# A change to a kernel

A Trainium2 kernel in raw Bass. Each change is traced through the code before it is run; then its result is given, and at the end why.

## The inputs

From the reference program:

~~~python
kernel_name = 'mk_cond_resid_d2_seqx_r2_6278c0'
_drawn_inputs = setup_inputs
def setup_inputs(seed: int=0):
    np.random.seed(seed)
    _w = jnp.asarray
    def _rec_inputs():
        import jax
        import jax.numpy as jnp
        _rk = jax.random.key(seed)
        x = -7.109e-05 + 0.9999 * jax.random.normal(jax.random.fold_in(_rk, 1), (32, 128, 2048), jnp.float32)
        _lenS = 128 - jax.random.randint(jax.random.fold_in(_rk, 7), (32,), 0, max(1, 128 // 4) + 1, jnp.int32)
        _lenS2 = 128 - jax.random.randint(jax.random.fold_in(_rk, 8), (32,), 0, max(1, 128 // 4) + 1, jnp.int32)
        itok_B_0_15 = jax.random.randint(jax.random.fold_in(_rk, 11), (32,), 0, 16, jnp.int32)
        itok_B_3_7 = jax.random.randint(jax.random.fold_in(_rk, 12), (32,), 3, 8, jnp.int32)
        return (x, itok_B_0_15, itok_B_3_7)
    x, itok_B_0_15, itok_B_3_7 = _rec_inputs()
    def _L0_cond_setup():
        import jax, jax.numpy as jnp
        import numpy as np
        B, C, T = (64, 128, 2048)
        S, D = (16, 128)
        key = jax.random.key(seed)
        k1, k2, k3 = jax.random.split(key, 3)
        x = jax.random.normal(k1, (B, C, T), dtype=jnp.float32)
        condition = jax.random.randint(k2, (B,), 0, S, dtype=jnp.int64)
        bound = float(np.sqrt(6.0 / C))
        weights = jax.random.uniform(k3, (S, C, D), dtype=jnp.float32, minval=-bound, maxval=bound)
        return {'x': x, 'condition': condition, 'weights': weights}
    _L0_cond_all = _L0_cond_setup()
    _L0_cond_in = {k: v for k, v in _L0_cond_all.items() if k in ('weights',)}
    del _L0_cond_all
    def _L1_cond_setup():
        import jax, jax.numpy as jnp
        import numpy as np
        MAX_LORAS, OUT, IN = (8, 2048, 2048)
        B, S = (4, 1024)
        key = jax.random.key(seed)
        k1, k2, k3 = jax.random.split(key, 3)
        x = jax.random.normal(k1, (B, S, IN), dtype=jnp.float32)
        weight = jax.random.normal(k2, (MAX_LORAS, OUT, IN), dtype=jnp.float32) * 0.02
        adapter_ids = jax.random.randint(k3, (B,), 0, MAX_LORAS, dtype=jnp.int32)
        return {'x': x, 'weight': weight, 'adapter_ids': adapter_ids}
    _L1_cond_all = _L1_cond_setup()
    _L1_cond_in = {k: v for k, v in _L1_cond_all.items() if k in ('weight',)}
    del _L1_cond_all
    return {'x': x, 'itok_B_0_15': itok_B_0_15, 'itok_B_3_7': itok_B_3_7, 'L0_cond_weights': _L0_cond_in['weights'], 'L1_cond_weight': _L1_cond_in['weight']}
def setup_inputs(seed=0):
    import zlib
    import numpy as np
    out = dict(_drawn_inputs(seed))
    spreads = {}
    factors = {}
    for name, (base, spread) in spreads.items():
        noise = np.random.default_rng([zlib.crc32(name.encode()), seed]).standard_normal(out[name].shape)
        drawn = base * np.exp(spread * noise) if base else spread * noise
        out[name] = jnp.asarray(drawn.astype(out[name].dtype))
    for name, factor in factors.items():
        out[name] = (out[name] * factor).astype(out[name].dtype)
    return out
~~~

## The kernel

This version passes the check below. Lines that stand in the diff are not repeated here, as marked.

~~~python
from contextlib import ExitStack
import concourse.bass as bass
from concourse import mybir
F32 = mybir.dt.float32
F32R = mybir.dt.float32r
I32 = mybir.dt.int32
ALU = mybir.AluOpType
COPY = mybir.ActivationFunctionType.Copy
AX_X = mybir.AxisListType.X
ds = bass.ds
P = 128
B = 32
T = 2048
NC = 512
CHUNKS = T // NC
STEPS = CHUNKS * B
KB = T // P
SQ = 32
QUAD = P // SQ
# ... lines 20 to 27 stand in the diff
DMA = 16
def build(nc, x, cond, adapter, w0, w1, out):
    ctx = ExitStack()
    with ctx:
        def sb(name, shape, dt=F32):
            return ctx.enter_context(nc.sbuf_tensor(name, shape, dt))
        def ps(name, shape):
# ... lines 35 to 75 stand in the diff
        sort_mm = sem("sort_mm")
        group_tables = sem("group_tables")
        step_tables = sem("step_tables")
        w_loaded = [sem(f"w_loaded{s}") for s in range(2)]
        w_diag = sem("w_diag")
        w_half_turned = sem("w_half_turned")
# ... lines 82 to 98 stand in the diff
            return eng.value_load(tab[row:row + 1, ds(t, 1)], min_val=0, max_val=most)
        def of_group(eng, row, q, most):
            return eng.value_load(group_tab[row:row + 1, ds(q, 1)], min_val=0, max_val=most)
        def count_groups(eng):
            return by_step(eng, GROUP, STEPS - 1, MAXQ - 1) + 1
        @block.sync
        def _(sp):
            sp.dma_start(ids_row[:], adapter.partition_broadcast(P)).then_inc(ids_loaded, DMA)
            sp.dma_start(cond_i[:], cond.rearrange("(b o) -> b o", o=1)).then_inc(ids_loaded, DMA)
            sp.wait_ge(group_tables, 1)
            rows = w1.rearrange("e o i -> (e o) i")
            def load_group(q):
                row = of_group(sp, ROW, q, rows.shape[0] - NC)
                chunk = rows[ds(row, NC), :].rearrange("(a p) i -> p a i", p=SQ)
                for m in range(PIECES):
# ... lines 114 to 120 stand in the diff
            sp.wait_ge(step_tables, 1)
            with sp.Fori(1, count_groups(sp)) as q:
# ... lines 123 to 195 stand in the diff
                        act.wait_ge(w_half_turned, m + 1)
                    else:
                        act.wait_ge(w_turned, m + 3)
# ... lines 199 to 252 stand in the diff
        def _(dve):
            done = [0]
            def link(instruction):
                done[0] += 1
                instruction.then_inc(sort_step, 1)
# ... lines 258 to 264 stand in the diff
            done[0] += 2
# ... lines 266 to 276 stand in the diff
            dve.wait_ge(ids_loaded, 2 * DMA)
            link(nc.vector.scalar_tensor_tensor(
# ... lines 279 to 285 stand in the diff
            nc.vector.tensor_scalar(not_before, key_row, col("key"), None, ALU.is_ge).then_inc(sort_step, 1)
            done[0] += 3
            dve.wait_ge(sort_step, done[0])
            nc.vector.tensor_scalar(before_group, key_row, col("group_key"), None, ALU.is_lt).then_inc(sort_step, 1)
            nc.vector.reduce_sum(col("rank"), before, AX_X).then_inc(sort_step, 1)
            done[0] += 2
            dve.wait_ge(sort_step, done[0])
            link(nc.vector.reduce_sum(col("start"), before_group, AX_X))
            link(nc.vector.tensor_tensor(col("first"), col("rank"), col("start"), ALU.is_equal))
            assert done[0] == RANKED
            nc.vector.tensor_scalar(at_step, counting, col("rank"), None, ALU.is_equal).then_inc(sort_step, 1)
# ... lines 297 to 303 stand in the diff
                                                in1=col("row"), op0=ALU.mult, op1=ALU.add))
# ... lines 305 to 340 stand in the diff
                    at = m * KP * NC + h * HALF
                    dve.wait_ge(w_rounded, 2 * m + h + 1)
                    last = nc.vector.tensor_tensor(w_low[:, at:at + HALF], w_turn[:, h * HALF:(h + 1) * HALF],
# ... lines 344 to 369 stand in the diff
            pe.wait_ge(sort_step, RANKED)
            nc.tensor.matmul(group_ps, not_before, col("first"), start=True, stop=True).then_inc(sort_mm, 1)
            pe.wait_ge(sort_step, GROUPED)
# ... lines 373 to 418 stand in the diff
def kernel(**inputs):
    import numpy as np
    import concourse.bacc as bacc
    from concourse.bass_utils import run_bass_kernel_spmd
    nc = bacc.Bacc("TRN2", target_bir_lowering=False, num_devices=1, dynamic_dma_scratch_size=1024)
    arrays, args = {}, []
    for name in _INS:
        a = np.ascontiguousarray(inputs[name])
        arrays[f"in_{name}"] = a
        args.append(nc.dram_tensor(f"in_{name}", a.shape, mybir.dt.from_np(a.dtype), kind="ExternalInput").ap())
    args.append(nc.dram_tensor("out", (B, P, T), F32, kind="ExternalOutput").ap())
    build(nc, *args)
    r = run_bass_kernel_spmd(nc, [arrays], core_ids=[0])
    return r.results[0]["out"]
~~~

## The check

Each version is built for the chip and then run in the instruction-level simulator with its race detector on. The run must end, and the outputs must be finite and agree with the reference within bounds. A version can fail by a data race, a semaphore race, a deadlock, NaN or inf, wrong values, a read of memory that it has not written, or a refusal by the build. The simulator fills memory that was never written with NaN and refuses most reads of bytes that still belong to an earlier tile.

## Change 1, to the kernel above

~~~diff
--- before.py
+++ after.py
@@ -20,8 +20,8 @@
 PIECES = 4
 KP = KB // PIECES
 PF = SQ * KP
+XF = T // QUAD
 OA = NC // SQ
-TURN = 6
 WBUF = KB * NC
 HALF = KP * NC // 2
 MAXQ = 32
@@ -35,41 +35,43 @@
             return ctx.enter_context(nc.psum_tensor(name, shape, F32))
         def sem(name):
             return ctx.enter_context(nc.semaphore(name))
-        y_dram = nc.dram_tensor("y_scratch", (B, P, T), F32, kind="Internal").ap()
         w_high = sb("w_high", [P, 2 * WBUF], F32R)
         w_low = sb("w_low", [P, 2 * WBUF], F32R)
         w_nat = [sb(f"w_nat{s}", [P, OA * PF]) for s in range(2)]
         w_turn = sb("w_turn", [P, KP * NC])
-        y_high = [sb(f"y_high{s}", [P, KB * P], F32R) for s in range(2)]
-        y_low = [sb(f"y_low{s}", [P, KB * P], F32R) for s in range(2)]
-        seq = [sb(f"seq{s}", [P, T]) for s in range(2)]
-        y_raw = sb("y_raw", [P, KB * P])
-        ring = [*seq, y_raw]
-        a0 = [sb(f"a0_{s}", [P, P]) for s in range(2)]
+        x_nat = sb("x_nat", [P, QUAD * XF])
+        x_turn = sb("x_turn", [P, KB * P])
+        x_high = [sb(f"x_high{s}", [P, KB * P], F32R) for s in range(2)]
+        x_low = [sb(f"x_low{s}", [P, KB * P], F32R) for s in range(2)]
+        z_raw = sb("z_raw", [P, NC])
+        z_high = sb("z_high", [P, NC], F32R)
+        z_low = sb("z_low", [P, NC], F32R)
+        a_full = sb("a_full", [P, P])
+        a_high = sb("a_high", [P, P], F32R)
+        a_low = sb("a_low", [P, P], F32R)
         out_sb = [sb(f"out_sb{s}", [P, NC]) for s in range(2)]
-        ident_zero = sb("ident_zero", [P, (2 * CHUNKS - 1) * P])
-        ident = ident_zero[:, (CHUNKS - 1) * P:CHUNKS * P]
+        ident = sb("ident", [P, P])
         chunk_seq, counting, key_row, not_before, at_step, own, before, before_group, hot = (
-            y_raw[:, i * P:(i + 1) * P] for i in range(9))
+            x_turn[:, i * P:(i + 1) * P] for i in range(9))
         by_group = hot[:, 0:2 * MAXQ]
         part_i = sb("part_i", [P, 1], I32)
         seq_i = sb("seq_i", [P, 1], I32)
         quad_i = sb("quad_i", [P, 1], I32)
         ids_row = sb("ids_row", [P, B], I32)
         cond_i = sb("cond_i", [B, 1], I32)
-        cols = sb("cols", [P, 16])
+        cols = sb("cols", [P, 15])
         COLS = ["seq", "cond", "result", "group", "first_row", "first_eye", "one",
-                "quad", "key", "group_key", "rank", "start", "first", "row", "eye", "group2"]
+                "quad", "key", "group_key", "rank", "start", "first", "row", "next_group"]
         def col(first, last=None):
             return cols[:, COLS.index(first):COLS.index(last or first) + 1]
         SEQ, COND, RESULT, GROUP = range(4)
-        step_tab = sb("step_tab", [4, STEPS], I32)
-        buffer_tab = sb("buffer_tab", [4, STEPS], I32)
-        ROW, EYE, FREE = range(3)
+        step_tab = sb("step_tab", [4, STEPS + 2], I32)
+        buffer_tab = sb("buffer_tab", [4, STEPS + 2], I32)
+        ROW, EYE, FIRST = range(3)
         group_tab = sb("group_tab", [3, 2 * MAXQ + 2], I32)
-        y_ps = ps("y_ps", [P, KB * P])
-        out_ps = [ps(f"out_ps{s}", [P, NC]) for s in range(2)]
-        group_ps, group_tab_ps, step_ps = out_ps[1][:, 0:1], out_ps[1][0:3, P:P + 2 * MAXQ], out_ps[0][0:4, 0:STEPS]
+        z_ps = [ps(f"z_ps{s}", [P, NC]) for s in range(2)]
+        out_ps = ps("out_ps", [P, NC])
+        group_ps, group_tab_ps, step_ps = z_ps[1][:, 0:1], z_ps[1][0:3, P:P + 2 * MAXQ], z_ps[0][0:4, 0:STEPS]
         ids_loaded = sem("ids_loaded")
         consts_made = sem("consts_made")
         sort_step = sem("sort_step")
@@ -82,17 +84,19 @@
         w_turned = sem("w_turned")
         w_rounded = sem("w_rounded")
         w_ready = sem("w_ready")
-        seq_loaded = [sem(f"seq_loaded{s}") for s in range(2)]
-        y_loaded = [sem(f"y_loaded{r}") for r in range(3)]
-        a_loaded = [sem(f"a_loaded{s}") for s in range(2)]
+        x_loaded = sem("x_loaded")
+        x_turned = sem("x_turned")
+        x_high_made = sem("x_high_made")
+        x_split = sem("x_split")
+        a_loaded = sem("a_loaded")
         a_ready = sem("a_ready")
-        y_made = sem("y_made")
-        y_high_made = sem("y_high_made")
-        y_raw_made = sem("y_raw_made")
-        y_split = sem("y_split")
-        y_stored = sem("y_stored")
+        a_high_made = sem("a_high_made")
+        a_split = sem("a_split")
         gemm_done = sem("gemm_done")
-        out_free = sem("out_free")
+        z_copied = sem("z_copied")
+        z_split = sem("z_split")
+        out_made = sem("out_made")
+        out_copied = sem("out_copied")
         out_stored = [sem(f"out_stored{s}") for s in range(2)]
         block = ctx.enter_context(nc.Block())
         def by_step(eng, row, t, most, tab=step_tab):
@@ -114,7 +118,7 @@
                     s = m % 2
                     sp.wait_ge(w_turned, q * PIECES + m + 1)
                     for b in range(QUAD):
-                        i0 = (m * QUAD + b) * PF
+                        i0 = b * (T // QUAD) + m * PF
                         sp.dma_start(w_nat[s][b * SQ:(b + 1) * SQ, :].rearrange("p (a f) -> p a f", f=PF),
                                      chunk[:, :, i0:i0 + PF]).then_inc(w_loaded[s], DMA)
             load_group(0)
@@ -123,73 +127,85 @@
                 load_group(q)
         @block.gpsimd
         def _(pool):
-            nc.gpsimd.memset(ident_zero[:], 0.0).then_inc(consts_made, 1)
+            nc.gpsimd.memset(ident[:], 0.0).then_inc(consts_made, 1)
             nc.gpsimd.iota(chunk_seq.rearrange("p (c b) -> p c b", b=B), [[256, CHUNKS], [1, B]], channel_multiplier=0,
                            allow_small_or_imprecise_dtypes=True).then_inc(consts_made, 1)
             nc.gpsimd.iota(counting, [[1, P]], channel_multiplier=0,
                            allow_small_or_imprecise_dtypes=True).then_inc(consts_made, 1)
             nc.gpsimd.iota(part_i[:], [[0, 1]], channel_multiplier=1).then_inc(consts_made, 1)
             pool.wait_ge(consts_made, 1)
-            nc.gpsimd.affine_select(out=ident, in_=ident, compare_op=ALU.not_equal, fill=1.0, base=0,
+            nc.gpsimd.affine_select(out=ident[:], in_=ident[:], compare_op=ALU.not_equal, fill=1.0, base=0,
                                     pattern=[[-1, P]], channel_multiplier=1).then_inc(consts_made, 1)
             pool.wait_ge(consts_made, 5)
-            def first_weights(p, s):
-                pool.wait_ge(a_loaded[s], (p + 1) * DMA)
-                nc.gpsimd.tensor_tensor(a0[s][:], a0[s][:], ident, ALU.add).then_inc(a_ready, 1)
-            def low_part(t, s, raw):
-                pool.wait_ge(y_high_made, t + 1)
-                nc.gpsimd.tensor_tensor(y_low[s][:], raw, y_high[s][:], ALU.subtract).then_inc(y_split, 1)
-            def low_part_0(t, s):
-                pool.wait_ge(y_raw_made, t + 1)
-                low_part(t, s, y_raw[:])
-            first_weights(0, 0)
-            with pool.Fori(0, B // 2 - 1) as p:
-                first_weights(p, 1)
-                low_part_0(2 * p, 0)
-                first_weights(p + 1, 0)
-                low_part_0(2 * p + 1, 1)
-            first_weights(B // 2 - 1, 1)
-            low_part_0(B - 2, 0)
-            low_part_0(B - 1, 1)
-            with pool.Fori(0, (STEPS - B) // TURN) as k:
-                for d in range(TURN):
-                    low_part(k * TURN + (B + d), d % 2, ring[d % 3][:])
+            def x_rest(t, s):
+                pool.wait_ge(x_high_made, t + 1)
+                nc.gpsimd.tensor_tensor(x_low[s][:], x_turn[:], x_high[s][:], ALU.subtract).then_inc(x_split, 1)
+            def z_rest(t):
+                pool.wait_ge(z_copied, 2 * t + 2)
+                nc.gpsimd.tensor_tensor(z_low[:], z_raw[:], z_high[:], ALU.subtract).then_inc(z_split, 1)
+            def a_parts(t):
+                pool.wait_ge(a_loaded, (t + 1) * DMA)
+                nc.gpsimd.tensor_tensor(a_full[:], a_full[:], ident[:], ALU.add).then_inc(a_ready, 1)
+                pool.wait_ge(a_high_made, t + 1)
+                nc.gpsimd.tensor_tensor(a_low[:], a_full[:], a_high[:], ALU.subtract).then_inc(a_split, 1)
+            x_rest(0, 0)
+            x_rest(1, 1)
+            a_parts(0)
+            with pool.Fori(0, STEPS // 2 - 1) as p:
+                for s in (1, 0):
+                    t = 2 * p + (2 - s)
+                    z_rest(t - 1)
+                    x_rest(t + 1, 1 - s)
+                    a_parts(t)
+            z_rest(STEPS - 2)
+            a_parts(STEPS - 1)
+            z_rest(STEPS - 1)
         @block.scalar
         def _(act):
-            act.sem_inc(out_free, 2)
-            def load_x(p, s):
-                b = by_step(act, SEQ, 2 * p + s, B - 1)
-                c = by_step(act, COND, 2 * p + s, w0.shape[0] - 1)
-                act.dma_start(seq[s][:], x[ds(b, 1), :, :].rearrange("o c t -> (o c) t")).then_inc(seq_loaded[s], DMA)
-                act.dma_start(a0[s][:], w0[ds(c, 1), :, :].rearrange("o c d -> (o c) d")).then_inc(a_loaded[s], DMA)
-            def load_y(t, r):
+            act.sem_inc(out_copied, 1)
+            def load_x(t):
                 b = by_step(act, SEQ, t, B - 1)
-                act.dma_start(ring[r][:], y_dram[ds(b, 1), :, :].rearrange("o p n -> (o p) n")).then_inc(y_loaded[r], DMA)
-            def take_y(t, s, first=False):
-                act.wait_ge(y_made, t + 1)
-                if not first:
-                    act.wait_ge(gemm_done, t)
-                nc.scalar.activation(y_high[s][:], y_ps[:], COPY).then_inc(y_high_made, 1)
-                if not first:
-                    act.wait_ge(y_stored, t * DMA)
-                    act.wait_ge(y_split, t)
-                nc.scalar.activation(y_raw[:], y_ps[:], COPY).then_inc(y_raw_made, 1)
-                b = by_step(act, SEQ, t, B - 1)
-                act.wait_ge(y_raw_made, t + 1)
-                act.dma_start(y_dram[ds(b, 1), :, :].rearrange("o p n -> (o p) n"), y_raw[:]).then_inc(y_stored, DMA)
-            def take_result(p, s, first=False):
-                t = 2 * p + s
+                for j in range(QUAD):
+                    act.dma_start(x_nat[j * SQ:(j + 1) * SQ, :].rearrange("p (a f) -> p a f", a=QUAD),
+                                  x[ds(b, 1), :, j * XF:(j + 1) * XF].rearrange("o (a p) f -> p (o a) f", p=SQ))\
+                        .then_inc(x_loaded, DMA)
+            def load_a(t):
+                c = by_step(act, COND, t, w0.shape[0] - 1)
+                act.dma_start(a_full[:], w0[ds(c, 1), :, :].rearrange("o c d -> (o c) d")).then_inc(a_loaded, DMA)
+            def take_x(t, s):
+                act.wait_ge(x_turned, t + 1)
+                nc.scalar.activation(x_high[s][:], x_turn[:], COPY).then_inc(x_high_made, 1)
+            def take_z(t, s):
+                act.wait_ge(gemm_done, t + 2)
+                nc.scalar.activation(z_raw[:], z_ps[s][:], COPY).then_inc(z_copied, 1)
+                nc.scalar.activation(z_high[:], z_ps[s][:], COPY).then_inc(z_copied, 1)
+            def take_out(t, s, stored):
                 at = by_step(act, RESULT, t, B * P * T - NC)
-                if not first:
-                    act.wait_ge(out_stored[s], p * DMA)
-                act.wait_ge(gemm_done, t + 2)
-                nc.scalar.activation(out_sb[s][:], out_ps[s][:], COPY).then_inc(out_free, 1)
-                act.wait_ge(out_free, t + 3)
+                if stored is not None:
+                    act.wait_ge(out_stored[s], stored * DMA)
+                act.wait_ge(out_made, t + 1)
+                nc.scalar.activation(out_sb[s][:], out_ps[:], COPY).then_inc(out_copied, 1)
+                act.wait_ge(out_copied, t + 2)
                 act.dma_start(bass.AP(out.tensor, at, [[T, P], [1, NC]]), out_sb[s][:]).then_inc(out_stored[s], DMA)
+            def take_a(t):
+                act.wait_ge(a_ready, t + 1)
+                nc.scalar.activation(a_high[:], a_full[:], COPY).then_inc(a_high_made, 1)
+            def beside(t, s, stored, more=True):
+                take_z(t - 1, 1 - s)
+                act.wait_ge(a_split, t)
+                load_a(t)
+                if more:
+                    take_x(t + 1, 1 - s)
+                    load_x(t + 2)
+                take_out(t - 1, 1 - s, stored)
+                take_a(t)
+            act.wait_ge(consts_made, 1)
+            nc.scalar.activation(out_sb[0][:, 0:1], ident[:, 0:1], COPY)
             act.wait_ge(step_tables, 1)
-            load_x(0, 0)
-            act.wait_ge(w_loaded[0], QUAD * DMA)
-            load_x(0, 1)
+            load_x(0)
+            load_a(0)
+            take_x(0, 0)
+            load_x(1)
             for m in range(PIECES):
                 for h in range(2):
                     if h == 0:
@@ -199,54 +215,17 @@
                     at = m * KP * NC + h * HALF
                     nc.scalar.activation(w_high[:, at:at + HALF], w_turn[:, h * HALF:(h + 1) * HALF], COPY)\
                         .then_inc(w_rounded, 1)
-                if m == 0:
-                    act.wait_ge(y_made, 1)
-                    load_x(1, 0)
-                    take_y(0, 0, first=True)
-            act.wait_ge(y_made, 2)
-            load_x(1, 1)
-            take_y(1, 1)
-            take_result(0, 0, first=True)
-            act.wait_ge(y_made, 3)
-            load_x(2, 0)
-            take_y(2, 0)
-            take_result(0, 1, first=True)
-            with act.Fori(1, B // 2 - 2) as p:
-                act.wait_ge(y_made, 2 * p + 2)
-                load_x(p + 1, 1)
-                take_y(2 * p + 1, 1)
-                take_result(p, 0)
-                act.wait_ge(y_made, 2 * p + 3)
-                load_x(p + 2, 0)
-                take_y(2 * p + 2, 0)
-                take_result(p, 1)
-            p = B // 2 - 2
-            act.wait_ge(y_made, B - 2)
-            load_x(p + 1, 1)
-            take_y(B - 3, 1)
-            take_result(p, 0)
-            for t in (B - 3, B - 2):
-                act.wait_ge(y_made, t + 2)
-                load_y(t + 3, (t + 3) % B)
-                take_y(t + 1, (t + 1) % 2)
-                take_result(t // 2, t % 2)
-            act.wait_ge(y_stored, B * DMA)
-            def later_step(k, d, load=True):
-                t = k * TURN + (B + d)
-                act.wait_ge(y_loaded[d % 3], (k * (TURN // 3) + (d // 3 + 1)) * DMA)
-                act.wait_ge(gemm_done, t)
-                nc.scalar.activation(y_high[d % 2][:], ring[d % 3][:], COPY).then_inc(y_high_made, 1)
-                if load:
-                    act.wait_ge(y_split, t)
-                    load_y(t + 2, (d + 2) % 3)
-                take_result(k * (TURN // 2) + (B + d - 1) // 2, (d + 1) % 2)
-            turns = (STEPS - B) // TURN
-            with act.Fori(0, turns - 1) as k:
-                for d in range(TURN):
-                    later_step(k, d)
-            for d in range(TURN):
-                later_step(turns - 1, d, load=d < TURN - 2)
-            take_result(STEPS // 2 - 1, 1)
+            take_x(1, 1)
+            load_x(2)
+            take_a(0)
+            beside(1, 1, None)
+            beside(2, 0, None)
+            with act.Fori(1, STEPS // 2 - 1) as p:
+                beside(2 * p + 1, 1, p)
+                beside(2 * p + 2, 0, p)
+            beside(STEPS - 1, 1, STEPS // 2 - 1, more=False)
+            take_z(STEPS - 1, 1)
+            take_out(STEPS - 1, 1, STEPS // 2 - 1)
             for s in range(2):
                 act.wait_ge(out_stored[s], STEPS // 2 * DMA)
         @block.vector
@@ -258,7 +237,8 @@
                 dve.wait_ge(sort_step, done[0])
             dve.sem_inc(w_turned, 2)
             nc.vector.memset(cols[:], 0.0).then_inc(sort_step, 1)
-            done[0] = 1
+            nc.vector.memset(step_tab[:], 0).then_inc(sort_step, 1)
+            done[0] = 2
             dve.wait_ge(consts_made, 5)
             nc.vector.tensor_scalar(seq_i[:], part_i[:], B - 1, None, ALU.bitwise_and).then_inc(sort_step, 1)
             nc.vector.tensor_scalar(quad_i[:], part_i[:], P - B, None, ALU.bitwise_and).then_inc(sort_step, 1)
@@ -266,11 +246,9 @@
             dve.wait_ge(sort_step, done[0])
             nc.vector.tensor_copy(col("seq"), seq_i[:]).then_inc(sort_step, 1)
             nc.vector.tensor_copy(col("quad"), quad_i[:]).then_inc(sort_step, 1)
-            nc.vector.tensor_scalar(col("eye"), quad_i[:], -float(P // B), float((CHUNKS - 1) * P), ALU.mult,
-                                    ALU.add).then_inc(sort_step, 1)
             nc.vector.tensor_scalar(col("result"), quad_i[:], float(NC // B), None, ALU.mult).then_inc(sort_step, 1)
             nc.vector.memset(col("one"), 1.0).then_inc(sort_step, 1)
-            done[0] += 5
+            done[0] += 4
             dve.wait_ge(sort_step, done[0])
             link(nc.vector.scalar_tensor_tensor(out=col("result"), in0=col("seq"), scalar=float(P * T),
                                                 in1=col("result"), op0=ALU.mult, op1=ALU.add))
@@ -279,7 +257,7 @@
                 out=key_row.rearrange("p (c b) -> p c b", b=B),
                 in0=ids_row[:].unsqueeze(1).to_broadcast([P, CHUNKS, B]), scalar=float(B),
                 in1=chunk_seq.rearrange("p (c b) -> p c b", b=B), op0=ALU.mult, op1=ALU.add))
-            link(nc.vector.tensor_tensor(own, key_row, ident, ALU.mult))
+            link(nc.vector.tensor_tensor(own, key_row, ident[:], ALU.mult))
             link(nc.vector.reduce_sum(col("key"), own, AX_X))
             nc.vector.tensor_scalar(before, key_row, col("key"), None, ALU.is_lt).then_inc(sort_step, 1)
             nc.vector.tensor_tensor(col("group_key"), col("key"), col("seq"), ALU.subtract).then_inc(sort_step, 1)
@@ -297,7 +275,7 @@
             nc.vector.tensor_copy(col("cond")[0:B, :], cond_i[:]).then_inc(sort_step, 1)
             nc.vector.tensor_scalar(col("row"), col("quad"), -float(T // B * 256 // B - NC // B), None,
                                     ALU.mult).then_inc(sort_step, 1)
-            nc.vector.tensor_tensor(col("first_eye"), col("eye"), col("first"), ALU.mult).then_inc(sort_step, 1)
+            nc.vector.tensor_tensor(col("first_eye"), col("quad"), col("first"), ALU.mult).then_inc(sort_step, 1)
             done[0] += 4
             dve.wait_ge(sort_step, done[0])
             link(nc.vector.scalar_tensor_tensor(out=col("row"), in0=col("group_key"), scalar=float(T // B),
@@ -305,36 +283,42 @@
             nc.vector.tensor_tensor(col("first_row"), col("row"), col("first"), ALU.mult).then_inc(sort_step, 1)
             dve.wait_ge(sort_mm, 1)
             nc.vector.tensor_scalar(col("group"), group_ps, -1.0, None, ALU.add).then_inc(sort_step, 1)
-            nc.vector.tensor_scalar(col("group2"), group_ps, 1.0, None, ALU.add).then_inc(sort_step, 1)
+            nc.vector.tensor_copy(col("next_group"), group_ps).then_inc(sort_step, 1)
             done[0] += 3
             dve.wait_ge(sort_step, done[0])
             nc.vector.tensor_scalar(by_group[:, 0:MAXQ], counting[:, 0:MAXQ], col("group"), None,
                                     ALU.is_equal).then_inc(sort_step, 1)
-            nc.vector.tensor_scalar(by_group[:, MAXQ:], counting[:, 0:MAXQ], col("group2"), None,
+            nc.vector.tensor_scalar(by_group[:, MAXQ:], counting[:, 0:MAXQ], col("next_group"), None,
                                     ALU.is_ge).then_inc(sort_step, 1)
             done[0] += 2
             assert done[0] == GROUPED
             dve.wait_ge(sort_mm, 2)
             nc.vector.tensor_copy(group_tab[:, 0:2 * MAXQ], group_tab_ps).then_inc(group_tables, 1)
             dve.wait_ge(sort_mm, 3)
-            link(nc.vector.tensor_copy(step_tab[:], step_ps))
+            link(nc.vector.tensor_copy(step_tab[:, 0:STEPS], step_ps))
             nc.vector.tensor_scalar(buffer_tab[:], step_tab[:], 1, WBUF.bit_length() - 1, ALU.bitwise_and,
                                     ALU.logical_shift_left).then_inc(step_tables, 1)
-            def add_identity(q, m, eye):
-                s = m % 2
-                dve.wait_ge(w_loaded[s], (q * 2 + m // 2 + 1) * (QUAD * DMA))
-                squares = bass.AP(w_nat[s], 0, [[OA * PF, P], [KP * PF, QUAD], [PF + SQ, KP], [1, SQ]])
-                one = ident_zero[:, ds(eye + m * P, P)]
-                one = one.rearrange("p (b c) -> p b c", c=SQ).unsqueeze(2).to_broadcast([P, QUAD, KP, SQ])
+            def add_identity(n, m, eye):
+                squares = bass.AP(w_nat[m % 2], m * KP * PF, [[OA * PF, P], [PF + SQ, KP], [1, SQ]])
+                one = ident[:, ds(eye, SQ)].unsqueeze(1).to_broadcast([P, KP, SQ])
                 nc.vector.tensor_tensor(squares, squares, one, ALU.add).then_inc(w_diag, 1)
-                dve.wait_ge(w_diag, q * PIECES + m + 1)
+                dve.wait_ge(w_diag, n + 1)
             def turn(m, r0, r1):
-                nat = w_nat[m % 2][:].rearrange("p (a c r) -> p r a c", r=KP, c=SQ)
+                nat = w_nat[m % 2][:].rearrange("p (a r c) -> p r a c", r=KP, c=SQ)
                 turned = w_turn[:].rearrange("p (r a c) -> p r a c", r=KP, c=SQ)
                 return nc.vector.transpose(turned[:, r0:r1], nat[:, r0:r1])
-            eye = of_group(dve, EYE, 0, (CHUNKS - 1) * P)
+            def turn_x(t):
+                dve.wait_ge(x_loaded, t * (QUAD * DMA) + QUAD * DMA)
+                if not (isinstance(t, int) and t == 0):
+                    dve.wait_ge(x_split, t)
+                nc.vector.transpose(x_turn[:].rearrange("p (k a c) -> p k a c", a=QUAD, c=SQ),
+                                    x_nat[:].rearrange("p (a k c) -> p k a c", a=QUAD, c=SQ))\
+                    .then_inc(x_turned, 1)
+            eye = of_group(dve, EYE, 0, P - SQ)
+            turn_x(0)
             for m in range(PIECES):
-                add_identity(0, m, eye)
+                dve.wait_ge(w_loaded[m % 2], (m // 2 + 1) * (QUAD * DMA))
+                add_identity(m, m, eye)
                 turn(m, 0, KP // 2).then_inc(w_half_turned, 1)
                 turn(m, KP // 2, KP).then_inc(w_turned, 1)
                 for h in range(2):
@@ -344,26 +328,40 @@
                                                    w_high[:, at:at + HALF], ALU.subtract)
                 last.then_inc(w_ready, 1)
                 dve.wait_ge(w_ready, m + 1)
-            def prepare(q, buf, eye):
-                for m in range(PIECES):
+            turn_x(1)
+            def prepare(q, buf, eye, pieces):
+                for m in pieces:
                     n = q * PIECES + m
                     at = buf * WBUF + m * KP * NC
                     high = w_high[:, at:at + KP * NC]
                     low = w_low[:, at:at + KP * NC]
-                    add_identity(q, m, eye)
+                    dve.wait_ge(w_loaded[m % 2], (q * 2 + m // 2 + 1) * (QUAD * DMA))
+                    add_identity(n, m, eye)
                     turn(m, 0, KP).then_inc(w_turned, 1)
                     dve.wait_ge(w_turned, n + 3)
                     nc.vector.tensor_copy(high, w_turn[:]).then_inc(w_rounded, 1)
                     dve.wait_ge(w_rounded, n + PIECES + 1)
                     nc.vector.tensor_tensor(low, w_turn[:], high, ALU.subtract).then_inc(w_ready, 1)
                     dve.wait_ge(w_ready, n + 1)
-            prepare(1, 1, of_group(dve, EYE, 1, (CHUNKS - 1) * P))
-            with dve.Fori(2, count_groups(dve), 2) as q:
-                eyes = [of_group(dve, EYE, q + buf, (CHUNKS - 1) * P) for buf in range(2)]
-                frees = [of_group(dve, FREE, q + (MAXQ + buf), STEPS) for buf in range(2)]
-                for buf in range(2):
-                    dve.wait_ge(gemm_done, frees[buf] + 1)
-                    prepare(q + buf, buf, eyes[buf])
+            def turn_ahead(start, end):
+                with dve.If(end > start):
+                    with dve.Fori(start, end) as t:
+                        turn_x(t + 2)
+            def beside(q, buf, first=False):
+                eye = of_group(dve, EYE, q + 1, P - SQ)
+                start = of_group(dve, FIRST, q + MAXQ, STEPS - 1)
+                if not first:
+                    dve.wait_ge(gemm_done, start + 1)
+                prepare(q + 1, buf, eye, range(0, PIECES // 2))
+                turn_x(start + 2)
+                prepare(q + 1, buf, eye, range(PIECES // 2, PIECES))
+                turn_ahead(start + 1, of_group(dve, FIRST, q + (MAXQ + 1), STEPS - 1))
+            beside(0, 1, first=True)
+            with dve.Fori(1, count_groups(dve) - 1, 2) as q:
+                beside(q, 0)
+                beside(q + 1, 1)
+            last_start = of_group(dve, FIRST, count_groups(dve) + (MAXQ - 1), STEPS - 1)
+            turn_ahead(last_start, STEPS - 1)
         @block.tensor
         def _(pe):
             pe.sem_inc(gemm_done, 1)
@@ -373,46 +371,41 @@
             nc.tensor.matmul(group_tab_ps, col("first_row", "one"), by_group, start=True, stop=True).then_inc(sort_mm, 1)
             nc.tensor.matmul(step_ps, col("seq", "group"), at_step, start=True, stop=True).then_inc(sort_mm, 1)
             pe.wait_ge(step_tables, 1)
-            def first_layer(p, s, first=False):
-                t = 2 * p + s
-                pe.wait_ge(seq_loaded[s], (p + 1) * DMA)
-                pe.wait_ge(a_ready, t + 1)
-                if not first:
-                    pe.wait_ge(y_raw_made, t)
-                blocks = seq[s][:].rearrange("c (m j r) -> c m r j", m=PIECES, r=KP)
-                for k in range(KB):
-                    last = nc.tensor.matmul(y_ps[:, k * P:(k + 1) * P], blocks[:, k // KP, k % KP, :], a0[s][:],
-                                            start=True, stop=True)
-                last.then_inc(y_made, 1)
-            def gemm(t, s):
+            def high_passes(t, s):
                 q = by_step(pe, GROUP, t, MAXQ - 1)
                 at = by_step(pe, GROUP, t, WBUF, buffer_tab)
-                pe.wait_ge(y_high_made, t + 1)
-                pe.wait_ge(out_free, t + 1)
+                pe.wait_ge(x_high_made, t + 1)
                 for k in range(KB):
                     if k % KP == 0:
                         pe.wait_ge(w_ready, q * PIECES + (k // KP + 1))
-                    ys = y_high[s][:, k * P:(k + 1) * P]
-                    nc.tensor.matmul(out_ps[s][:], ys, w_high[:, ds(at + k * NC, NC)], start=(k == 0), stop=False)
-                    nc.tensor.matmul(out_ps[s][:], ys, w_low[:, ds(at + k * NC, NC)], start=False, stop=False)
-                pe.wait_ge(y_split, t + 1)
+                    xs = x_high[s][:, k * P:(k + 1) * P]
+                    nc.tensor.matmul(z_ps[s][:], xs, w_high[:, ds(at + k * NC, NC)], start=(k == 0), stop=False)
+                    nc.tensor.matmul(z_ps[s][:], xs, w_low[:, ds(at + k * NC, NC)], start=False, stop=False)
+                return at
+            def low_pass(t, s, at):
+                pe.wait_ge(x_split, t + 1)
                 for k in range(KB):
-                    ys = y_low[s][:, k * P:(k + 1) * P]
-                    last = nc.tensor.matmul(out_ps[s][:], ys, w_high[:, ds(at + k * NC, NC)],
+                    xs = x_low[s][:, k * P:(k + 1) * P]
+                    last = nc.tensor.matmul(z_ps[s][:], xs, w_high[:, ds(at + k * NC, NC)],
                                             start=False, stop=(k == KB - 1))
                 last.then_inc(gemm_done, 1)
-            first_layer(0, 0, first=True)
-            with pe.Fori(0, B // 2 - 1) as p:
-                first_layer(p, 1)
-                gemm(2 * p, 0)
-                first_layer(p + 1, 0)
-                gemm(2 * p + 1, 1)
-            first_layer(B // 2 - 1, 1)
-            gemm(B - 2, 0)
-            gemm(B - 1, 1)
-            with pe.Fori(B // 2, STEPS // 2) as p:
-                gemm(2 * p, 0)
-                gemm(2 * p + 1, 1)
+            def by_a(t):
+                pe.wait_ge(z_split, t + 1)
+                pe.wait_ge(a_split, t + 1)
+                pe.wait_ge(out_copied, t + 1)
+                nc.tensor.matmul(out_ps[:], a_high[:], z_high[:], start=True, stop=False)
+                nc.tensor.matmul(out_ps[:], a_high[:], z_low[:], start=False, stop=False)
+                nc.tensor.matmul(out_ps[:], a_low[:], z_high[:], start=False, stop=True).then_inc(out_made, 1)
+            def step(t, s):
+                at = high_passes(t, s)
+                by_a(t - 1)
+                low_pass(t, s, at)
+            low_pass(0, 0, high_passes(0, 0))
+            with nc.Fori(0, STEPS // 2 - 1, engines=(mybir.EngineType.PE,), hint_back_edge=True) as p:
+                step(2 * p + 1, 1)
+                step(2 * p + 2, 0)
+            step(STEPS - 1, 1)
+            by_a(STEPS - 1)
 RANKED = 19
 GROUPED = 29
 _INS = ["x", "itok_B_0_15", "itok_B_3_7", "L0_cond_weights", "L1_cond_weight"]
~~~

### Trace

1. Hunks in order.
   - Constants: `XF = 512` is added and `TURN` dropped.
   - Buffers: `y_*`, `seq`, `a0` and `y_dram` go. `x_nat`, `x_turn`, `x_high/low[2]`, `z_raw/high/low`, `a_full/high/low`, `ident`, 15 `cols` and 130-column step tables arrive. PSUM becomes `z_ps[2]` and `out_ps`.
   - Semaphores: `x_*`, `a_*`, `z_*`, `out_made` and `out_copied`.
   - SP: `i0` is now `b*512 + m*128`.
   - Pool: `x_rest`, `z_rest`, `a_parts`.
   - ACT: a one-column copy of `ident` into `out_sb[0]`, then `beside`.
   - DVE: table columns, `add_identity`, `turn`, `turn_x`, `turn_ahead`.
   - PE: `high_passes`, `low_pass`, `by_a`.

2. Space. The weights are unchanged. The old y/seq/ring buffers took 57344 bytes, `a0` 1024 and `ident_zero` 3584. The new x buffers take 49152, z 6144, a 1536 and `ident` 512. The total shrinks. PSUM falls from six banks to three.

3. Counts. The added `step_tab` memset makes `done[0] = 2`; dropping the `eye` column turns `+= 5` into `+= 4`. `RANKED` 19 and `GROUPED` 29 still hold. `COLS` has 15 names for 15 columns, and `first_row..one` is still three adjacent columns.

4. Group table. `next_group` is group+1, so column `MAXQ + j` counts steps with group < j, which is the first step of group j. Adapters 3..7 with four chunks give at most 20 groups, always a multiple of 4. The highest column read is 32+19 = 51, inside the 64 written.

5. Weight arithmetic. `w_nat[32b+p, a, f]` holds W[a*32+p, b*512+m*128+f]. After `turn`, partition 32b+c at k = 4m+r holds contraction index b*512 + k*32 + c. `x_nat[32j+p, a, f]` holds x[a*32+p, j*512+f], and `turn_x` puts index j*512 + k*32 + c on partition 32j+c. The two match. The identity lies at b = chunk, a = 4m+r, c = p, at offset m*512 + r*160 + c. `ident[32b+p, eye+c]` with eye = 32*chunk is 1 exactly there, and `quad` is that value. Exchanging the two linear layers keeps the result.

6. Is each x turned once? With group starts 0, s1, s2: `turn_x(0)` and `turn_x(1)`, then `beside(0)` turns 2 and `turn_ahead(1, s1)` turns 3..s1+1; `beside(1)` turns s1+2. The tail turns last_start+2..128. `load_x(128)`, from `beside(126, ...)`, reads the zeroed table column 128. `turn_x(128)` waits for 129*64 on `x_loaded` and 128 on `x_split`; both arrive. `x_nat` is reloaded only after `take_x(t+1)` waits `x_turned >= t+2`, so loads never share the count.

7. Weight buffers. `beside(q)` waits `gemm_done >= start+1`, meaning every step before group q has finished; group q+1 replaces group q-1. The loop for 20 groups runs q = 1,3,..,17 and prepares 2..19.

8. Deadlock. At group start s, DVE needs x(s+2), which ACT loads in `beside(s)` after `gemm_done >= s+1` and `x_turned >= s+2`. Neither needs group q+1. `x_split >= s+2` comes from Pool after `z_rest(s-1)` and needs only `take_z(s-1)`. PE's `by_a(t-1)` needs `a_split >= t`, from `a_parts(t-1)`, and `out_copied >= t`, from `take_out(t-2)` plus the initial 1. In the last trip `a_parts(127)` needs `take_a(127)`, after `out_made` 127, after `z_rest(126)`, which precedes it on Pool. No cycle appears.

9. Reuse of x and z. Does step t+1 overwrite `z_ps` before `take_z(t-1)` has read it? PE passed `z_split >= t` in `by_a(t-1)`, and Pool incremented it after `z_copied >= 2t`, both copies. Ordered. `z_high` and `z_low` are rewritten after `out_made >= t-1`, which ends the earlier `by_a`. `x_high[s]` is rewritten after `take_z(t-1)` has seen gemm t-1 done.

10. Reuse of a and out. `a_full` is reloaded after `a_split >= t`, which follows `a_high_made`. `a_high` is rewritten after `out_made >= t`. `out_sb` counts: `take_out(2p, 0, p)` waits for exactly p earlier stores, and 63 for step 126. `out_ps` is guarded by `out_copied`.

11. Scratch in `x_turn`. `turn_x(0)` overwrites the sort tables. PE's reads end by `sort_mm` 3, which DVE waits; Pool's iotas are inside `consts_made` 5. Closed.

12. The new ACT read: `act.wait_ge(consts_made, 1)` then `activation(out_sb[0][:, 0:1], ident[:, 0:1], COPY)`. Who writes `ident`? Pool's memset (first increment) and then `affine_select(out=ident[:], in_=ident[:], ...)`, which waits only `pool.wait_ge(consts_made, 1)` and brings the fifth increment. ACT is released at 1, so the memset is before its read. Is the select before or after it? ACT does not wait for 5, the activation increments nothing, and before the select Pool waits for nothing from ACT. The select's diagonal lands in column 0 on partition 0, and its output covers the column on every partition. ACT and Pool are separate instruction streams; the Trainium skill's architecture page says they meet only through semaphores. The read and the write of `ident[:, 0:1]` are unordered.

13. Can a later wait order them? `act.wait_ge(step_tables, 1)` follows the read in ACT's stream, and comes from DVE after `consts_made` 5; it says the select has finished by then, not that the read fell on either side of it. The copied value is never used: `take_out(0, 0, None)` overwrites all of `out_sb[0]`. So the numbers are unharmed, but the overlap remains for a detector. Three iotas sit between the memset and the select on Pool, so a quick ACT may finish first; that is timing, not order.

14. Remaining places: `dve.If`, `Fori` with register bounds and the PE `nc.Fori(..., hint_back_edge=True)` are forms the earlier code does not use. The Trainium skill does not say how the builder treats them.

15. Weighing. Values, counts, reuse and progress close. The one open place is ACT's copy of `ident[:, 0:1]` beside Pool's in-place `affine_select`, both released by `consts_made >= 1`. It is met at the start and no semaphore orders it, so a data race is the forecast. The remaining chance of a pass is that the detector judges by the actual timing, in which the read may come well before the write.

Verdict before the run: it fails with a data race (chance of passing: 36 in 100).

### Result

The version failed with a data race.

~~~text
RaceCondition: Single-core race (core 0)
WRITE(ident) without proper synchronization with prior op READ(ident) which is Activation instruction #1, but this WRITE is only synchronized with Activation instructions through #0.
Prior Instruction I-348 : ACT Activation wait:S[consts_made]>=1 out=[dt.float32@out_sb0_set:[[512, 128], [1, 1]]] in=[dt.float32@ident_set:[[128, 128], [1, 1]], 0, 1, 0] func=ActivationFunctionType.Copy 
Current Instruction I-279 :  PL TensorScalarAffineSelect out=[dt.float32@ident_set:[[128, 128], [1, 128]]] in=[R[Pool_val_1065353216_280], dt.float32@ident_set:[[128, 128], [1, 128]]] base=0 pattern=[[-1, 128]] channel_multiplier=1 compare_op=AluOpType.not_equal fill_value=nan  update:S[consts_made]++1
~~~

## Trying a fix

Step 12 found this: ACT's I-348 reads `ident` after `S[consts_made]>=1`, while Pool's `affine_select`, I-279, writes it in place and brings the fifth increment. ACT's wait must count all five; the Pool side has no semaphore from the read to wait on.

~~~diff
--- before.py
+++ after.py
@@ -200,5 +200,5 @@
                 take_out(t - 1, 1 - s, stored)
                 take_a(t)
-            act.wait_ge(consts_made, 1)
+            act.wait_ge(consts_made, 5)
             nc.scalar.activation(out_sb[0][:, 0:1], ident[:, 0:1], COPY)
             act.wait_ge(step_tables, 1)
~~~

The memset, three `iota`s and the select supply exactly five increments, and none waits for ACT, so the wait ends and the read follows the last write of `ident`. No total or buffer changes. `out_sb[0]` is rewritten only after `out_made`, which depends on later ACT work. The risk is a fault the early stop hid, in the new register-bound loops or `dve.If`; the counts and reuse recounted leave that small. Chance of passing: 81 in 100.

The patched version gave wrong values.

~~~text
output 0 (32, 128, 2048): relative error 9.706e-01 (under 2e-2 is asked for); farthest at (21, 97, 1352): -9.383745193481445 for 5.232165336608887
~~~

### A second try, on top of the first

The race is gone; the run now ends and shows wrong values that it hid. DVE copies `cond_i`, 32 rows, only to `col("cond")[0:B, :]`; the `cols` memset leaves partitions 32 to 127 at 0. Partition 32*chunk + seq stands for one step, and keys sort by chunk first, so steps 32 to 127 get COND 0. The old kernel read COND for the first 32 steps only. The change's `load_a(t)` reads it at every step, so chunks 1 to 3 take `w0[0]`. The farthest element, column 1352, lies in chunk 2; three wrong quarters fit the error 9.706e-01. Each chunk's partitions need the condition. Four loads supply it at the source; the wait then counts five DMAs.

~~~diff
--- before.py
+++ after.py
@@ -59,5 +59,5 @@
         quad_i = sb("quad_i", [P, 1], I32)
         ids_row = sb("ids_row", [P, B], I32)
-        cond_i = sb("cond_i", [B, 1], I32)
+        cond_i = sb("cond_i", [P, 1], I32)
         cols = sb("cols", [P, 15])
         COLS = ["seq", "cond", "result", "group", "first_row", "first_eye", "one",
@@ -109,5 +109,6 @@
         def _(sp):
             sp.dma_start(ids_row[:], adapter.partition_broadcast(P)).then_inc(ids_loaded, DMA)
-            sp.dma_start(cond_i[:], cond.rearrange("(b o) -> b o", o=1)).then_inc(ids_loaded, DMA)
+            for j in range(CHUNKS):
+                sp.dma_start(cond_i[j * B:(j + 1) * B, :], cond.rearrange("(b o) -> b o", o=1)).then_inc(ids_loaded, DMA)
             sp.wait_ge(group_tables, 1)
             rows = w1.rearrange("e o i -> (e o) i")
@@ -253,5 +254,5 @@
             link(nc.vector.scalar_tensor_tensor(out=col("result"), in0=col("seq"), scalar=float(P * T),
                                                 in1=col("result"), op0=ALU.mult, op1=ALU.add))
-            dve.wait_ge(ids_loaded, 2 * DMA)
+            dve.wait_ge(ids_loaded, (1 + CHUNKS) * DMA)
             link(nc.vector.scalar_tensor_tensor(
                 out=key_row.rearrange("p (c b) -> p c b", b=B),
@@ -273,5 +274,5 @@
             assert done[0] == RANKED
             nc.vector.tensor_scalar(at_step, counting, col("rank"), None, ALU.is_equal).then_inc(sort_step, 1)
-            nc.vector.tensor_copy(col("cond")[0:B, :], cond_i[:]).then_inc(sort_step, 1)
+            nc.vector.tensor_copy(col("cond"), cond_i[:]).then_inc(sort_step, 1)
             nc.vector.tensor_scalar(col("row"), col("quad"), -float(T // B * 256 // B - NC // B), None,
                                     ALU.mult).then_inc(sort_step, 1)
~~~

Every sorted position now carries its sequence's condition, so `load_a` picks the right matrix in all four chunks. The wait counts one id load plus four condition loads, 80 in all, and DVE alone waits on `ids_loaded`. The copy keeps its single increment, so 19 and 29 stand, and `cond_i` costs no more bytes per partition. Recounting the layouts, the identity square and the group columns finds no other wrong index; a second value fault is the remaining risk. Chance of passing: 91 in 100.

The patched version passed the check.

The run confirms both faults cured: the wait for 5 puts the read after the select, and the four loads give every chunk its conditions. The first try adds no order beyond need: the select follows the three `iota`s on Pool, so a wait for it waits for them too. "Chunks 1 to 3 take `w0[0]`" fits the first try's wrong values; no run looked at one chunk alone. The patched version was not run on a chip.

## Why change 1 failed

Engines run independent instruction streams joined by semaphores, as the Trainium skill's architecture page states, so ACT's wait for the first increment does not order its read against the `affine_select`, which brings the fifth. Before the change, no printed ACT line read `ident`.

On a chip (not run) this pair should do no harm. The copied column lands in `out_sb[0]`, and `take_out(0, 0, None)` overwrites the whole buffer on the same engine before any store; either value of `ident` is discarded.

The second fault's rule: a zeroed table row is a legal index, so nothing but the values shows that it was never filled.

The trace in hindsight. The forecast was right, and by the real cause: step 12 decided it, with step 13 showing that the copied value is dead.

Step 15's "Values, counts, reuse and progress close" is false for the values, as the first try's run showed: the trace checked the weight layouts and never asked which rows of `cond` are filled.

Step 14's "forms the earlier code does not use" is false for register bounds: `dve.Fori(2, count_groups(dve), 2)` stood there before. The patched version settles the doubt over `dve.If` and the PE `nc.Fori`, as it builds and passes in the simulator.

Step 8's "needs only `take_z(s-1)`" is too narrow: `x_rest(s+1)` also waits for `x_high_made >= s+2`, which `take_x(s+1)` brings, and it follows `a_parts(s-1)` on Pool. No cycle comes of this.

The failing run of change 1 settles step 15's doubt about a detector that judges by timing: the read came before the write there, and the pair was still reported.

To carry over. When a new early read of a shared constant waits on a counting semaphore, wait for a count that includes the increment of the last in-place writer, not only the first, or make that writer wait for the read. When a table column begins to serve every step, check that all its rows are filled.
